# A change to a kernel

A Trainium2 kernel in Tile for eight cores. Each change is traced through the code before it is run; then its result is given, and at the end why.

## The inputs

From the reference program:

~~~python
kernel_name = 'mk_xattn_ffn_d2_seqx_r8_54e696'
~~~

The reference program's inputs, by name, type and shape, before any split over the cores:

~~~text
x: bfloat16 [32, 128, 128]
ctx_1024: bfloat16 [32, 128, 128]
L0_xattn_w_q: bfloat16 [128, 128]
L0_xattn_b_q: bfloat16 [128]
L0_xattn_w_k: bfloat16 [128, 128]
L0_xattn_b_k: bfloat16 [128]
L0_xattn_w_v: bfloat16 [128, 128]
L0_xattn_b_v: bfloat16 [128]
L0_xattn_w_o: bfloat16 [128, 128]
L0_xattn_b_o: bfloat16 [128]
L0_ffn_gate_w: bfloat16 [8, 128]
L0_ffn_expert_w: bfloat16 [8, 128, 128]
L1_xattn_Wq: bfloat16 [128, 128]
L1_xattn_bq: bfloat16 [128]
L1_xattn_Wk: bfloat16 [128, 128]
L1_xattn_bk: bfloat16 [128]
L1_xattn_Wv: bfloat16 [128, 128]
L1_xattn_bv: bfloat16 [128]
L1_xattn_Wo: bfloat16 [128, 128]
L1_xattn_bo: bfloat16 [128]
L1_ffn_router_w: bfloat16 [128, 8]
L1_ffn_gate_proj: bfloat16 [8, 128, 352]
L1_ffn_up_proj: bfloat16 [8, 128, 352]
L1_ffn_down_proj: bfloat16 [8, 352, 128]
~~~

## The kernel

This version passes the check below.

~~~python
import heapq
import numpy as np
import concourse.bass as bass
import concourse.tile as tile
from concourse import mybir
BF = mybir.dt.bfloat16
FH = mybir.dt.float16
F32 = mybir.dt.float32
U32 = mybir.dt.uint32
ACTF = mybir.ActivationFunctionType
ALU = mybir.AluOpType
PSUM = bass.MemoryType.PSUM
NB = 4
P = 128
H = 16
DH = 8
E = 8
F = 352
SCALE = float(1.0 / np.sqrt(8.0))
def input_shard_spec():
    ax = ("core_a", "core_b", "hbm")
    return {"x": (ax, None, None), "ctx_1024": (ax, None, None)}
def kernel(tc, ins, outs):
    nc = tc.nc
    out = outs[0]
    x_d, ctx_d = ins["x"], ins["ctx_1024"]
    hm = ((np.arange(P)[:, None] // DH) % 4 == np.arange(4)[None, :]).astype(np.float32)
    cst_d = nc.inline_tensor(np.concatenate([hm, np.tile(np.arange(8, dtype=np.float32), (P, 1))], axis=1), "c_f32")
    with (
        tc.tile_pool(name="const", bufs=1) as cp,
        tc.tile_pool(name="work", bufs=4) as wp,
        tc.tile_pool(name="ps", bufs=8, space=PSUM) as ps,
    ):
        def gen(shape, dt=F32):
            return ps.tile(shape, dt, name="g", tag="g")
        def wk(shape, dt, name, bufs=None):
            if bufs is None:
                return wp.tile(shape, dt, name=name, tag=name)
            return wp.tile(shape, dt, name=name, tag=name, bufs=bufs)
        cx = cp.tile([P, NB, P], BF, name="cx")
        nc.scalar.dma_start(out=cx[:], in_=ctx_d.rearrange("b t d -> t b d"))
        xb = cp.tile([P, NB, P], BF, name="xb")
        nc.sync.dma_start(out=xb[:], in_=x_d.rearrange("b t d -> t b d"))
        w0 = cp.tile([P, 4, P], BF, name="w0")
        names0 = ["L0_xattn_w_q", "L0_xattn_w_k", "L0_xattn_w_v", "L0_xattn_w_o"]
        nc.scalar.dma_start(out=w0[:, 1, :], in_=ins[names0[1]][:, :])
        cst = cp.tile([P, 12], F32, name="cst")
        nc.sync.dma_start(out=cst[:], in_=cst_d[:])
        hmask = cst[:, 0:4]
        iota8 = cst[:, 4:12]
        nc.sync.dma_start(out=w0[:, 0, :], in_=ins[names0[0]][:, :])
        nc.sync.dma_start(out=w0[:, 2, :], in_=ins[names0[2]][:, :])
        nc.sync.dma_start(out=w0[:, 3, :], in_=ins[names0[3]][:, :])
        bo = cp.tile([P, 2, P], BF, name="bo")
        nc.sync.dma_start(out=bo[:, 0, :], in_=ins["L0_xattn_b_o"][:].partition_broadcast(P))
        gw = cp.tile([E, P], BF, name="gw")
        nc.sync.dma_start(out=gw[:], in_=ins["L0_ffn_gate_w"][:, :])
        ew = cp.tile([P, E, P], BF, name="ew")
        nc.sync.dma_start(out=ew[:], in_=ins["L0_ffn_expert_w"].rearrange("e f h -> f e h"))
        w1 = cp.tile([P, 4, P], BF, name="w1")
        for i, n in enumerate(["L1_xattn_Wq", "L1_xattn_Wk", "L1_xattn_Wv", "L1_xattn_Wo"]):
            nc.sync.dma_start(out=w1[:, i, :], in_=ins[n][:, :])
        nc.sync.dma_start(out=bo[:, 1, :], in_=ins["L1_xattn_bo"][:].partition_broadcast(P))
        rw = cp.tile([P, E], BF, name="rw")
        nc.sync.dma_start(out=rw[:], in_=ins["L1_ffn_router_w"][:, :])
        wg = cp.tile([P, E * F + 32], BF, name="wg")
        wu = cp.tile([P, E * F + 32], BF, name="wu")
        nc.sync.dma_start(out=wg[:, :E * F].rearrange("d (e f) -> d e f", e=E),
                          in_=ins["L1_ffn_gate_proj"].rearrange("e d f -> d e f"))
        nc.sync.dma_start(out=wu[:, :E * F].rearrange("d (e f) -> d e f", e=E),
                          in_=ins["L1_ffn_up_proj"].rearrange("e d f -> d e f"))
        wd = cp.tile([P, E, 3, P], BF, name="wd")
        dn = ins["L1_ffn_down_proj"]
        nc.sync.dma_start(out=wd[:, :, 0, :], in_=dn[:, 0:128, :].rearrange("e f d -> f e d"))
        nc.sync.dma_start(out=wd[:, :, 1, :], in_=dn[:, 128:256, :].rearrange("e f d -> f e d"))
        nc.sync.dma_start(out=wd[:96, :, 2, :], in_=dn[:, 256:352, :].rearrange("e f d -> f e d"))
        if True:
            zero = cp.tile([P, 512], BF, name="zero")
            idb = cp.tile([P, P], BF, name="idb")
            idh = cp.tile([P, P], FH, name="idh")
            mhalf = cp.tile([P, NB], F32, name="mhalf")
            pb = cp.tile([P, 4], BF, name="pb")
            pbf = cp.tile([P, 4], F32, name="pbf")
            nc.vector.memset(zero[:], 0.0)
            nc.vector.memset(idb[:], 1.0)
            nc.vector.memset(mhalf[:], -0.5)
            nc.gpsimd.affine_select(out=idb[:], in_=idb[:], pattern=[[-1, P]], compare_op=ALU.is_equal, fill=0.0,
                                    base=0, channel_multiplier=1)
            for i, n in enumerate(["L0_xattn_b_q", "L0_xattn_b_v", "L1_xattn_bq", "L1_xattn_bv"]):
                nc.gpsimd.dma_start(out=pb[:, i:i + 1], in_=ins[n][:].unsqueeze(1))
            nc.vector.tensor_copy(idh[:], idb[:])
            warm = gen([P, 512])
            for _ in range(7):
                nc.tensor.matmul(warm[:], lhsT=zero[:, 0:P], rhs=zero[:], start=True, stop=True)
            cxT = cp.tile([P, NB, P], BF, name="cxT")
            w0T = cp.tile([P, 4, P], BF, name="w0T")
            W = [[w0T[:, i, :] for i in range(4)], [w1[:, i, :] for i in range(4)]]
            xn0 = cp.tile([P, NB, P], FH, name="xn0")
            xnT = cp.tile([P, NB, P], FH, name="xnT")
            mv0 = cp.tile([P, NB, 2], F32, name="mv0")
            rs0 = cp.tile([P, NB], F32, name="rs0")
            KT, V = [None] * 2, [None] * 2
            KT[0] = cp.tile([P, 4, NB * P], FH, name="ktm0")
            KT[1] = cp.tile([P, 4, NB * P], FH, name="ktm1")
            V[0] = cp.tile([P, NB, H, DH + 1], FH, name="v0")
            V[1] = cp.tile([P, NB, H, DH + 1], FH, name="v1")
            def stats0(b):
                st = wk([P, 6], F32, "st")
                nc.vector.bn_stats(out=st[:], in_=xb[:, b, :])
                nc.vector.bn_aggr(out=mv0[:, b, :], in_=st[:])
            def rstd0(b0, b1):
                nc.vector.tensor_scalar(rs0[:, b0:b1], mv0[:, b0:b1, 1], 1e-5, None, ALU.add)
                nc.gpsimd.tensor_tensor(rs0[:, b0:b1], rs0[:, b0:b1], mhalf[:, b0:b1], ALU.pow)
            def norm0(b):
                nc.vector.tensor_scalar(xn0[:, b, :], xb[:, b, :], mv0[:, b, 0:1], rs0[:, b:b + 1], ALU.subtract, ALU.mult)
            def transposed(src_aps, ident, dt):
                tp = gen([P, len(src_aps), P], dt)
                for i, s in enumerate(src_aps):
                    nc.tensor.transpose(tp[:, i, :], s, ident)
                return tp
            stats0(0)
            rstd0(0, 1)
            t_cx = transposed([cx[:, b, :] for b in range(NB)], idb[:], BF)
            nc.scalar.copy(cxT[:], t_cx[:])
            t_wk = transposed([w0[:, 1, :]], idb[:], BF)
            nc.vector.tensor_copy(w0T[:, 1:2, :], t_wk[:])
            t_wq = transposed([w0[:, 0, :]], idb[:], BF)
            nc.vector.tensor_copy(w0T[:, 0:1, :], t_wq[:])
            g_k = gen([P, NB * P])
            nc.tensor.matmul(g_k[:], lhsT=W[0][1], rhs=cxT[:].rearrange("p b t -> p (b t)"), start=True, stop=True)
            norm0(0)
            t_x0 = transposed([xn0[:, 0, :]], idh[:], FH)
            for j in range(2):
                nc.scalar.mul(KT[0][:, j, :], g_k[:], hmask[:, j:j + 1])
            for j in range(2, 4):
                nc.vector.tensor_scalar(KT[0][:, j, :], g_k[:], hmask[:, j:j + 1], None, ALU.mult)
                if j == 2:
                    nc.vector.tensor_copy(xnT[:, 0:1, :], t_x0[:])
            nc.gpsimd.tensor_copy(pbf[:, 0:2], pb[:, 0:2])
            for b in range(1, NB):
                stats0(b)
            rstd0(1, 4)
            t_wv = transposed([w0[:, 2, :]], idb[:], BF)
            nc.scalar.copy(w0T[:, 2:3, :], t_wv[:])
            t_wo = transposed([w0[:, 3, :]], idb[:], BF)
            def setup1():
                yield "P", 0.1
                nc.gpsimd.memset(V[0][:, :, :, DH:DH + 1], 1.0)
                g = gen([P, NB, H, DH])
                for b in range(NB):
                    nc.tensor.matmul(g[:, b, :, :].rearrange("p h d -> p (h d)"), lhsT=cxT[:, b, :], rhs=W[0][2],
                                     start=True, stop=True)
                for b in range(1, NB):
                    norm0(b)
                yield "V", 0.7
                t_x = transposed([xn0[:, b, :] for b in range(1, NB)], idh[:], FH)
                yield "P", 0.3
                nc.vector.tensor_copy(xnT[:, 1:NB, :], t_x[:])
                yield "V", 0.3
                nc.vector.tensor_copy(V[0][:, :, :, 0:DH], g[:])
                yield "V", 0.6
                nc.scalar.copy(w0T[:, 3:4, :], t_wo[:])
                yield "A", 0.2
            ewT = cp.tile([P, E, P], BF, name="ewT")
            gwT = cp.tile([P, E], BF, name="gwT")
            cmask = cp.tile([P, P], BF, name="cmask")
            def setup2():
                yield None, 2.0
                tp = gen([P, E], BF)
                nc.tensor.transpose(tp[:], gw[:], idb[:E, :E])
                nc.vector.tensor_copy(gwT[:], tp[:])
                nc.gpsimd.memset(cmask[:], 0.0)
                nc.gpsimd.affine_select(out=cmask[:], in_=cmask[:], pattern=[[1, P]], compare_op=ALU.is_ge, fill=-30000.0,
                                        base=0, channel_multiplier=-1)
                nc.gpsimd.tensor_copy(pbf[:, 2:4], pb[:, 2:4])
                nc.gpsimd.memset(wg[:, E * F:], 0.0)
                nc.gpsimd.memset(wu[:, E * F:], 0.0)
                yield "G", 1.0
                for k in range(2):
                    tp = gen([P, 4, P], BF)
                    for i in range(4):
                        nc.tensor.transpose(tp[:, i, :], ew[:, 4 * k + i, :], idb[:])
                    yield "P", 0.45
                    nc.vector.tensor_copy(ewT[:, 4 * k:4 * k + 4, :], tp[:])
                    yield "V", 0.33
                kt = cp.tile([P, NB * P], FH, name="kt1")
                g = gen([P, NB * P])
                nc.tensor.matmul(g[:], lhsT=W[1][1], rhs=cxT[:].rearrange("p b t -> p (b t)"), start=True, stop=True)
                yield "P", 0.43
                nc.scalar.copy(kt[:], g[:])
                yield "A", 0.48
                for j in range(4):
                    nc.vector.tensor_scalar(KT[1][:, j, :], kt[:], hmask[:, j:j + 1], None, ALU.mult)
                    yield "V", 0.26
                nc.gpsimd.memset(V[1][:, :, :, DH:DH + 1], 1.0)
                g = gen([P, NB, H, DH])
                for b in range(NB):
                    nc.tensor.matmul(g[:, b, :, :].rearrange("p h d -> p (h d)"), lhsT=cxT[:, b, :], rhs=W[1][2],
                                     start=True, stop=True)
                yield "P", 0.43
                nc.scalar.copy(V[1][:, :, :, 0:DH], g[:])
                yield "A", 0.48
            def layernorm(src, dst):
                st = wk([P, 6], F32, "st")
                nc.vector.bn_stats(out=st[:], in_=src)
                mv = wk([P, 2], F32, "mv")
                yield "V", 0.2
                nc.vector.bn_aggr(out=mv[:], in_=st[:])
                yield "V", 0.08
                rs = wk([P, 1], F32, "rs")
                nc.gpsimd.tensor_scalar(rs[:], mv[:, 1:2], 1e-5, None, ALU.add)
                nc.gpsimd.tensor_tensor(rs[:], rs[:], mhalf[:, 0:1], ALU.pow)
                yield "G", 0.78
                nc.vector.tensor_scalar(dst, src, mv[:, 0:1], rs[:], ALU.subtract, ALU.mult)
                yield "V", 0.3
            def attention(l, b, xT):
                q = gen([P, P])
                nc.tensor.matmul(q[:], lhsT=W[l][0], rhs=xT, start=True, stop=True)
                yield "P", 0.11
                qT = wk([P, P], FH, "qT")
                nc.vector.tensor_scalar(qT[:], q[:], pbf[:, 2 * l:2 * l + 1], None, ALU.add)
                yield "V", 0.26
                pr = wk([P, H, P], BF, "pr")
                for hf in range(2):
                    ss = []
                    for k in range(2):
                        s = gen([P, 4, P])
                        if l == 1:
                            nc.tensor.matmul(s[:], lhsT=idb[:], rhs=cmask[:].unsqueeze(1).broadcast_to([P, 4, P]),
                                             start=True, stop=False, skip_group_check=True)
                        ss.append(s)
                    for j in range(4):
                        for k in range(2):
                            r = slice(64 * hf + 32 * k, 64 * hf + 32 * k + 32)
                            nc.tensor.matmul(ss[k][:, j, :], lhsT=KT[l][r, j, b * P:(b + 1) * P], rhs=qT[r, :],
                                             start=(l == 0), stop=True, skip_group_check=True)
                    yield "P", 0.6 + 0.6 * l
                    for k in range(2):
                        g4 = 2 * hf + k
                        nc.scalar.activation(pr[:, 4 * g4:4 * g4 + 4, :], ss[k][:], ACTF.Exp, scale=SCALE)
                        yield "A", 0.48
                o = gen([P, H, DH + 1])
                for h in range(H):
                    nc.tensor.matmul(o[:, h, :], lhsT=pr[:, h, :], rhs=V[l][:, b, h, :], start=True, stop=True)
                yield "P", 0.43
                rc = wk([P, H], F32, "rc")
                nc.vector.reciprocal(rc[:], o[:, :, DH])
                on = wk([P, H, DH], FH, "on")
                nc.vector.tensor_tensor(on[:], o[:, :, 0:DH], rc[:].unsqueeze(2).broadcast_to([P, H, DH]), ALU.mult)
                yield "V", 0.5
                tp = gen([P, P], FH)
                nc.tensor.transpose(tp[:], on[:].rearrange("p h d -> p (h d)"), idh[:])
                yield "P", 0.11
                oT = wk([P, P], FH, "oT")
                nc.vector.tensor_scalar(oT[:], tp[:], pbf[:, 2 * l + 1:2 * l + 2], None, ALU.add)
                yield "V", 0.2
                y = gen([P, P])
                nc.tensor.matmul(y[:], lhsT=idb[:], rhs=bo[:, l, :], start=True, stop=False)
                if l == 0:
                    nc.tensor.matmul(y[:], lhsT=idb[:], rhs=xb[:, b, :], start=False, stop=False)
                nc.tensor.matmul(y[:], lhsT=oT[:], rhs=W[l][3], start=False, stop=True)
                yield "P", 0.33
                return y
            def transpose1(src, dst):
                tp = gen([P, P], FH)
                nc.tensor.transpose(tp[:], src, idh[:])
                yield "P", 0.11
                nc.scalar.copy(dst, tp[:])
                yield "A", 0.16
            def spread(w8, xn, dst):
                dg = wk([P, E, P], FH, "dg")
                for k in range(2):
                    nc.gpsimd.affine_select(out=dg[:, 4 * k:4 * k + 4, :], in_=w8[:, 4 * k:4 * k + 4].unsqueeze(2).broadcast_to([P, 4, P]),
                                            pattern=[[0, 4], [-1, P]], compare_op=ALU.is_equal, fill=0.0, base=0, channel_multiplier=1)
                yield "G", 1.16
                for k in range(2):
                    g = gen([P, 4, P])
                    nc.tensor.matmul(g[:].rearrange("p e t -> p (e t)"), lhsT=xn,
                                     rhs=dg[:, 4 * k:4 * k + 4, :].rearrange("p e t -> p (e t)"), start=True, stop=True)
                    yield "P", 0.43
                    if k == 0:
                        nc.scalar.copy(dst[:, 4 * k:4 * k + 4, :], g[:])
                        yield "A", 0.48
                    else:
                        nc.vector.tensor_copy(dst[:, 4 * k:4 * k + 4, :], g[:])
                        yield "V", 0.6
            x3 = cp.tile([P, NB, P], F32, name="x3")
            x3nT = cp.tile([P, NB, P], FH, name="x3nT")
            xw = [cp.tile([P, E, 2, P], FH, name="xw%d" % i) for i in range(2)]
            fin = cp.tile([P, NB, P], BF, name="fin")
            state = {"exp": 0, "router": 0}
            def batch(b):
                y = yield from attention(0, b, xnT[:, b, :])
                x1 = wk([P, P], F32, "x1")
                nc.scalar.copy(x1[:], y[:])
                xn = wk([P, P], FH, "xn")
                yield from layernorm(y[:], xn[:])
                xT = wk([P, P], FH, "xT")
                yield from transpose1(xn[:], xT[:])
                gs = gen([P, E])
                nc.tensor.matmul(gs[:], lhsT=xT[:], rhs=gwT[:], start=True, stop=True)
                yield "P", 0.05
                m8 = wk([P, 8], F32, "m8")
                nc.vector.max(out=m8[:], in_=gs[:])
                yield "V", 0.1
                i8 = wk([P, 8], U32, "i8")
                nc.vector.max_index(out=i8[:], in_max=m8[:], in_values=gs[:])
                yield "V", 0.1
                oh = wk([P, E], FH, "oh")
                nc.vector.tensor_tensor(oh[:], iota8, i8[:, 0:1].broadcast_to([P, E]), ALU.is_equal)
                yield "V", 0.1
                xe = wk([P, E, P], FH, "xe")
                yield from spread(oh[:], xn[:], xe)
                y = gen([P, P])
                nc.tensor.matmul(y[:], lhsT=xT[:], rhs=idh[:], start=True, stop=False)
                for e in range(E):
                    nc.tensor.matmul(y[:], lhsT=xe[:, e, :], rhs=ewT[:, e, :], start=False, stop=(e == E - 1))
                yield "P", 0.9
                x2 = wk([P, P], F32, "x2")
                nc.vector.tensor_tensor(x2[:], y[:], x1[:], ALU.add)
                yield "V", 0.2
                xn = wk([P, P], FH, "xn")
                yield from layernorm(x2[:], xn[:])
                xT = wk([P, P], FH, "xT")
                yield from transpose1(xn[:], xT[:])
                y = yield from attention(1, b, xT[:])
                nc.vector.tensor_tensor(x3[:, b, :], y[:], x2[:], ALU.add)
                yield "V", 0.2
                state["exp"] += 1
                xn = wk([P, P], FH, "xn")
                yield from layernorm(x3[:, b, :], xn[:])
                yield from transpose1(xn[:], x3nT[:, b, :])
                rs = gen([P, E])
                nc.tensor.matmul(rs[:], lhsT=x3nT[:, b, :], rhs=rw[:], start=True, stop=True)
                yield "P", 0.05
                m8 = wk([P, 8], F32, "m8")
                nc.vector.max(out=m8[:], in_=rs[:])
                yield "V", 0.1
                df = wk([P, 2], F32, "df")
                nc.vector.tensor_tensor(df[:, 0:1], m8[:, 0:1], m8[:, 1:2], ALU.subtract)
                nc.scalar.activation(df[:, 1:2], df[:, 0:1], ACTF.Tanh, scale=0.5)
                i8 = wk([P, 8], U32, "i8")
                nc.vector.max_index(out=i8[:], in_max=m8[:], in_values=rs[:])
                yield "V", 0.15
                oh2 = wk([P, 2, E], F32, "oh2")
                nc.vector.tensor_tensor(oh2[:], iota8.unsqueeze(1).broadcast_to([P, 2, E]),
                                        i8[:, 0:2].unsqueeze(2).broadcast_to([P, 2, E]), ALU.is_equal)
                hd = wk([P, 2, E], F32, "hd")
                yield "V", 0.1
                nc.vector.tensor_tensor(hd[:, 0, :], oh2[:, 0, :], oh2[:, 1, :], ALU.subtract)
                nc.vector.tensor_tensor(hd[:, 1, :], oh2[:, 0, :], oh2[:, 1, :], ALU.add)
                yield "V", 0.2
                w8f = wk([P, E], F32, "w8f")
                nc.vector.scalar_tensor_tensor(w8f[:], hd[:, 0, :], df[:, 1:2], hd[:, 1, :], ALU.mult, ALU.add)
                yield "V", 0.1
                w8 = wk([P, E], FH, "w8")
                nc.vector.tensor_scalar(w8[:], w8f[:], 0.5, None, ALU.mult)
                yield "V", 0.1
                yield from spread(w8[:], xn[:], xw[b // 2][:, :, b % 2, :])
                state["router"] += 1
            def moe(hf):
                while state["exp"] < NB or state["router"] < 2 * hf + 2:
                    yield None, 0.3
                xT = x3nT[:, 2 * hf:2 * hf + 2, :].rearrange("p b t -> p (b t)")
                pend = None
                y = None
                def down(u, hh):
                    for k in range(2):
                        e, i = divmod(2 * u + k, 3)
                        kk = 96 if i == 2 else 128
                        for t in range(2):
                            nc.tensor.matmul(y[:, t, :], lhsT=hh[:kk, k, 128 * t:128 * t + 128], rhs=wd[:kk, e, i, :],
                                             start=(u == 0 and k == 0 and t == 0), stop=(u == 11 and k == 1), skip_group_check=True)
                for u in range(12):
                    gp = gen([P, 2, 256])
                    for k in range(2):
                        e, i = divmod(2 * u + k, 3)
                        c = e * F + 128 * i
                        nc.tensor.matmul(gp[:, k, :], lhsT=wg[:, c:c + 128], rhs=xT, start=True, stop=True)
                    sg = wk([P, 2, 256], FH, "sg", 3)
                    nc.scalar.activation(sg[:], gp[:], ACTF.Silu)
                    up = gen([P, 2, 256])
                    for k in range(2):
                        e, i = divmod(2 * u + k, 3)
                        c = e * F + 128 * i
                        nc.tensor.matmul(up[:, k, :], lhsT=wu[:, c:c + 128],
                                         rhs=xw[hf][:, e, :, :].rearrange("p b t -> p (b t)"), start=True, stop=True)
                    yield "P", 0.55
                    hh = wk([P, 2, 256], FH, "hh", 4)
                    nc.vector.tensor_tensor(hh[:], up[:], sg[:], ALU.mult)
                    if pend is not None:
                        if y is None:
                            y = gen([P, 2, P])
                        down(*pend)
                        yield "P", 0.3
                    pend = (u, hh)
                down(*pend)
                nc.vector.tensor_tensor(fin[:, 2 * hf:2 * hf + 2, :], y[:], x3[:, 2 * hf:2 * hf + 2, :], ALU.add)
            free = {"P": 0.0, "A": 0.0, "V": 0.0, "G": 0.0, None: 0.0}
            heap = [(0.0, 8, setup1()), (0.0, 9, setup2())] + [(2.4 * b, b, batch(b)) for b in range(NB)] + [(1.0, 10, moe(0)), (1.0, 11, moe(1))]
            heapq.heapify(heap)
            while heap:
                t, k, gen_ = heapq.heappop(heap)
                try:
                    e, dt = next(gen_)
                except StopIteration:
                    continue
                if e == "P":
                    dt *= 0.6
                done = (t if e is None else max(t, free[e])) + dt
                free[e] = done
                heapq.heappush(heap, (done + 0.17, k, gen_))
        every = cp.tile([P, 8, NB * P], BF, name="every")
        with tc.collective(replica_groups=[list(range(8))], shared_outs=[every[:]], sems=1) as cc:
            (recv,) = cc.sems
            cc.remote_dma_broadcast_einops(every[:], fin[:].rearrange("p b d -> p (b d)"), remote_sem=recv, repeat="R p f -> S p R f")
            cc.wait_inc(recv, 16, acquire=[every[:]])
        nc.sync.dma_start(out=out.rearrange("(r b) t d -> t r b d", r=8),
                          in_=every[:].rearrange("p r (b d) -> p r b d", b=NB))
~~~

## The check

Each version is built for the chip and then run in the instruction-level simulator with its race detector on. The run must end, and the outputs must be finite and agree with the reference within bounds. A version can fail by a data race, a semaphore race, a deadlock, NaN or inf, wrong values, a read of memory that it has not written, or a refusal by the build. The simulator fills memory that was never written with NaN and refuses most reads of bytes that still belong to an earlier tile. Tile gives a tile its slot at its first write; tiles of one tag take their slots in the order in which the code first writes them, while other ready work may be reordered; a deadlock over slots is found when the kernel is built.

## Change 1, to the kernel above

~~~diff
--- before.py
+++ after.py
@@ -216,13 +216,17 @@
             def attention(l, b, xT):
                 q = gen([P, P])
                 nc.tensor.matmul(q[:], lhsT=W[l][0], rhs=xT, start=True, stop=True)
-                yield "P", 0.11
+                yield "P", 0.06
                 qT = wk([P, P], FH, "qT")
-                nc.vector.tensor_scalar(qT[:], q[:], pbf[:, 2 * l:2 * l + 1], None, ALU.add)
-                yield "V", 0.26
+                if l == 0:
+                    nc.vector.tensor_scalar(qT[:], q[:], pbf[:, 2 * l:2 * l + 1], None, ALU.add)
+                    yield "V", 0.26
+                else:
+                    nc.scalar.activation(qT[:], q[:], ACTF.Identity, bias=pbf[:, 2 * l:2 * l + 1])
+                    yield "A", 0.25
                 pr = wk([P, H, P], BF, "pr")
+                ss = []
                 for hf in range(2):
-                    ss = []
                     for k in range(2):
                         s = gen([P, 4, P])
                         if l == 1:
@@ -232,17 +236,18 @@
                     for j in range(4):
                         for k in range(2):
                             r = slice(64 * hf + 32 * k, 64 * hf + 32 * k + 32)
-                            nc.tensor.matmul(ss[k][:, j, :], lhsT=KT[l][r, j, b * P:(b + 1) * P], rhs=qT[r, :],
+                            nc.tensor.matmul(ss[2 * hf + k][:, j, :], lhsT=KT[l][r, j, b * P:(b + 1) * P], rhs=qT[r, :],
                                              start=(l == 0), stop=True, skip_group_check=True)
-                    yield "P", 0.6 + 0.6 * l
-                    for k in range(2):
-                        g4 = 2 * hf + k
-                        nc.scalar.activation(pr[:, 4 * g4:4 * g4 + 4, :], ss[k][:], ACTF.Exp, scale=SCALE)
-                        yield "A", 0.48
-                o = gen([P, H, DH + 1])
-                for h in range(H):
-                    nc.tensor.matmul(o[:, h, :], lhsT=pr[:, h, :], rhs=V[l][:, b, h, :], start=True, stop=True)
-                yield "P", 0.43
+                    yield ("P", 0.4 + 0.5 * l) if hf == 0 else ("P", 0.4 + 0.5 * l, "bg")
+                o = None
+                for g4 in range(4):
+                    nc.scalar.activation(pr[:, 4 * g4:4 * g4 + 4, :], ss[g4][:], ACTF.Exp, scale=SCALE)
+                    yield ("A", 0.48, "run") if g4 < 3 else ("A", 0.48)
+                    if o is None:
+                        o = gen([P, H, DH + 1])
+                    for h in range(4 * g4, 4 * g4 + 4):
+                        nc.tensor.matmul(o[:, h, :], lhsT=pr[:, h, :], rhs=V[l][:, b, h, :], start=True, stop=True)
+                    yield ("P", 0.12) if g4 == 3 else ("P", 0.12, "bg")
                 rc = wk([P, H], F32, "rc")
                 nc.vector.reciprocal(rc[:], o[:, :, DH])
                 on = wk([P, H, DH], FH, "on")
@@ -250,40 +255,34 @@
                 yield "V", 0.5
                 tp = gen([P, P], FH)
                 nc.tensor.transpose(tp[:], on[:].rearrange("p h d -> p (h d)"), idh[:])
-                yield "P", 0.11
-                oT = wk([P, P], FH, "oT")
-                nc.vector.tensor_scalar(oT[:], tp[:], pbf[:, 2 * l + 1:2 * l + 2], None, ALU.add)
-                yield "V", 0.2
                 y = gen([P, P])
                 nc.tensor.matmul(y[:], lhsT=idb[:], rhs=bo[:, l, :], start=True, stop=False)
                 if l == 0:
                     nc.tensor.matmul(y[:], lhsT=idb[:], rhs=xb[:, b, :], start=False, stop=False)
+                yield "P", 0.18
+                oT = wk([P, P], FH, "oT")
+                if l == 0:
+                    nc.vector.tensor_scalar(oT[:], tp[:], pbf[:, 2 * l + 1:2 * l + 2], None, ALU.add)
+                    yield "V", 0.2
+                else:
+                    nc.scalar.activation(oT[:], tp[:], ACTF.Identity, bias=pbf[:, 2 * l + 1:2 * l + 2])
+                    yield "A", 0.25
                 nc.tensor.matmul(y[:], lhsT=oT[:], rhs=W[l][3], start=False, stop=True)
-                yield "P", 0.33
+                yield "P", 0.06
                 return y
             def transpose1(src, dst):
                 tp = gen([P, P], FH)
                 nc.tensor.transpose(tp[:], src, idh[:])
-                yield "P", 0.11
+                yield "P", 0.06
                 nc.scalar.copy(dst, tp[:])
                 yield "A", 0.16
-            def spread(w8, xn, dst):
+            def diagonals(w8):
                 dg = wk([P, E, P], FH, "dg")
                 for k in range(2):
                     nc.gpsimd.affine_select(out=dg[:, 4 * k:4 * k + 4, :], in_=w8[:, 4 * k:4 * k + 4].unsqueeze(2).broadcast_to([P, 4, P]),
                                             pattern=[[0, 4], [-1, P]], compare_op=ALU.is_equal, fill=0.0, base=0, channel_multiplier=1)
-                yield "G", 1.16
-                for k in range(2):
-                    g = gen([P, 4, P])
-                    nc.tensor.matmul(g[:].rearrange("p e t -> p (e t)"), lhsT=xn,
-                                     rhs=dg[:, 4 * k:4 * k + 4, :].rearrange("p e t -> p (e t)"), start=True, stop=True)
-                    yield "P", 0.43
-                    if k == 0:
-                        nc.scalar.copy(dst[:, 4 * k:4 * k + 4, :], g[:])
-                        yield "A", 0.48
-                    else:
-                        nc.vector.tensor_copy(dst[:, 4 * k:4 * k + 4, :], g[:])
-                        yield "V", 0.6
+                    yield ("G", 0.58, "run") if k == 0 else ("G", 0.58)
+                return dg
             x3 = cp.tile([P, NB, P], F32, name="x3")
             x3nT = cp.tile([P, NB, P], FH, name="x3nT")
             xw = [cp.tile([P, E, 2, P], FH, name="xw%d" % i) for i in range(2)]
@@ -293,6 +292,7 @@
                 y = yield from attention(0, b, xnT[:, b, :])
                 x1 = wk([P, P], F32, "x1")
                 nc.scalar.copy(x1[:], y[:])
+                yield "A", 0.16, "bg"
                 xn = wk([P, P], FH, "xn")
                 yield from layernorm(y[:], xn[:])
                 xT = wk([P, P], FH, "xT")
@@ -302,20 +302,31 @@
                 yield "P", 0.05
                 m8 = wk([P, 8], F32, "m8")
                 nc.vector.max(out=m8[:], in_=gs[:])
-                yield "V", 0.1
+                yield "V", 0.08
                 i8 = wk([P, 8], U32, "i8")
                 nc.vector.max_index(out=i8[:], in_max=m8[:], in_values=gs[:])
-                yield "V", 0.1
+                ys = wk([P, E, P], FH, "xe")
+                yv = []
+                for k in range(2):
+                    g = gen([P, 4, P])
+                    nc.tensor.matmul(g[:].rearrange("p e t -> p (e t)"), lhsT=xT[:],
+                                     rhs=ewT[:, 4 * k:4 * k + 4, :].rearrange("p e t -> p (e t)"), start=True, stop=True)
+                    yv.append(g)
+                yield "P", 0.43, "bg"
+                yield "V", 0.08
                 oh = wk([P, E], FH, "oh")
                 nc.vector.tensor_tensor(oh[:], iota8, i8[:, 0:1].broadcast_to([P, E]), ALU.is_equal)
-                yield "V", 0.1
-                xe = wk([P, E, P], FH, "xe")
-                yield from spread(oh[:], xn[:], xe)
+                yield "V", 0.08
+                nc.scalar.copy(ys[:, 0:4, :], yv[0][:])
+                yield "A", 0.48, "bg"
+                nc.vector.tensor_copy(ys[:, 4:8, :], yv[1][:])
+                yield "V", 0.6, "bg"
+                dg = yield from diagonals(oh[:])
                 y = gen([P, P])
-                nc.tensor.matmul(y[:], lhsT=xT[:], rhs=idh[:], start=True, stop=False)
+                nc.tensor.matmul(y[:], lhsT=idh[:], rhs=xn[:], start=True, stop=False)
                 for e in range(E):
-                    nc.tensor.matmul(y[:], lhsT=xe[:, e, :], rhs=ewT[:, e, :], start=False, stop=(e == E - 1))
-                yield "P", 0.9
+                    nc.tensor.matmul(y[:], lhsT=dg[:, e, :], rhs=ys[:, e, :], start=False, stop=(e == E - 1))
+                yield "P", 0.5
                 x2 = wk([P, P], F32, "x2")
                 nc.vector.tensor_tensor(x2[:], y[:], x1[:], ALU.add)
                 yield "V", 0.2
@@ -335,28 +346,40 @@
                 yield "P", 0.05
                 m8 = wk([P, 8], F32, "m8")
                 nc.vector.max(out=m8[:], in_=rs[:])
-                yield "V", 0.1
+                yield "V", 0.08
+                i8 = wk([P, 8], U32, "i8")
+                nc.vector.max_index(out=i8[:], in_max=m8[:], in_values=rs[:])
                 df = wk([P, 2], F32, "df")
                 nc.vector.tensor_tensor(df[:, 0:1], m8[:, 0:1], m8[:, 1:2], ALU.subtract)
+                yield "V", 0.2
                 nc.scalar.activation(df[:, 1:2], df[:, 0:1], ACTF.Tanh, scale=0.5)
-                i8 = wk([P, 8], U32, "i8")
-                nc.vector.max_index(out=i8[:], in_max=m8[:], in_values=rs[:])
-                yield "V", 0.15
+                yield "A", 0.1, "bg"
                 oh2 = wk([P, 2, E], F32, "oh2")
                 nc.vector.tensor_tensor(oh2[:], iota8.unsqueeze(1).broadcast_to([P, 2, E]),
                                         i8[:, 0:2].unsqueeze(2).broadcast_to([P, 2, E]), ALU.is_equal)
                 hd = wk([P, 2, E], F32, "hd")
+                nc.gpsimd.tensor_tensor(hd[:, 0, :], oh2[:, 0, :], oh2[:, 1, :], ALU.subtract)
+                nc.gpsimd.tensor_tensor(hd[:, 1, :], oh2[:, 0, :], oh2[:, 1, :], ALU.add)
                 yield "V", 0.1
-                nc.vector.tensor_tensor(hd[:, 0, :], oh2[:, 0, :], oh2[:, 1, :], ALU.subtract)
-                nc.vector.tensor_tensor(hd[:, 1, :], oh2[:, 0, :], oh2[:, 1, :], ALU.add)
-                yield "V", 0.2
+                yield "G", 0.35
                 w8f = wk([P, E], F32, "w8f")
                 nc.vector.scalar_tensor_tensor(w8f[:], hd[:, 0, :], df[:, 1:2], hd[:, 1, :], ALU.mult, ALU.add)
-                yield "V", 0.1
                 w8 = wk([P, E], FH, "w8")
                 nc.vector.tensor_scalar(w8[:], w8f[:], 0.5, None, ALU.mult)
-                yield "V", 0.1
-                yield from spread(w8[:], xn[:], xw[b // 2][:, :, b % 2, :])
+                yield "V", 0.3
+                dg = yield from diagonals(w8[:])
+                for k in range(2):
+                    g = gen([P, 4, P])
+                    nc.tensor.matmul(g[:].rearrange("p e t -> p (e t)"), lhsT=xn[:],
+                                     rhs=dg[:, 4 * k:4 * k + 4, :].rearrange("p e t -> p (e t)"), start=True, stop=True)
+                    yield "P", 0.22
+                    dst = xw[b // 2][:, 4 * k:4 * k + 4, b % 2, :]
+                    if k == 0:
+                        nc.scalar.copy(dst, g[:])
+                        yield "A", 0.48, "bg"
+                    else:
+                        nc.vector.tensor_copy(dst, g[:])
+                        yield "V", 0.6
                 state["router"] += 1
             def moe(hf):
                 while state["exp"] < NB or state["router"] < 2 * hf + 2:
@@ -402,14 +425,12 @@
             while heap:
                 t, k, gen_ = heapq.heappop(heap)
                 try:
-                    e, dt = next(gen_)
+                    e, dt, *kind = next(gen_)
                 except StopIteration:
                     continue
-                if e == "P":
-                    dt *= 0.6
                 done = (t if e is None else max(t, free[e])) + dt
                 free[e] = done
-                heapq.heappush(heap, (done + 0.17, k, gen_))
+                heapq.heappush(heap, (t if kind == ["bg"] else done if kind == ["run"] else done + 0.17, k, gen_))
         every = cp.tile([P, 8, NB * P], BF, name="every")
         with tc.collective(replica_groups=[list(range(8))], shared_outs=[every[:]], sems=1) as cc:
             (recv,) = cc.sems
~~~

### Trace

**Step 1. The diff, hunk by hunk.**
- `attention`, start: the qT bias-add goes to ScalarE for l=1 (`Identity`, bias from `pbf`); `ss` now collects four "g" tiles, indexed `ss[2 * hf + k]`.
- `attention`, middle: the exps are gathered into a `g4` loop, and `o` matmuls follow each exp for four heads; yields gain "bg" and "run" kinds.
- `attention`, end: `y` takes its bias and residual matmuls before `oT`; `oT` for l=1 goes to ScalarE.
- `transpose1`: yield time only. `spread` becomes `diagonals`, which returns `dg` (tag "dg").
- `batch`, layer 0: `ys` (tag "xe") = xT.T @ ewT, in two "g" tiles `yv`; then `dg` as lhsT with `ys` as rhs.
- `batch`, layer 1: max_index moved up, `hd` moved to GpSimd, spread inlined.
- The heap loop: `e, dt, *kind`, no 0.6 factor, re-push time depends on kind.

**Step 2. PSUM slots.** Tag "g" has 8 bank-sized slots. Does any holder's release need a later tile of that tag? `ss` needs only its exp; `o` needs exps of tiles that already hold slots; `tp` needs `oT`, and `y` is first written right after `tp`; `yv` needs only the copies to `ys`. Moe's `y` spans later tiles, at most two of eight slots. No cycle appears.

**Step 3. Work slots.** `pr`, `xn`, `dg`, `xe`, `oT`, `x1`, `x2` have 4 buffers, and four batches each keep at most one live. `dg` and `ys` are [128, 8, 128] fp16, 2048 bytes per partition, as `dg` and `xe` were. Space does not grow.

**Step 4. Operand legality.** `hd` on GpSimd reads `oh2` and writes SBUF, with no PSUM operand. The `Identity` activations read PSUM `q` and `tp` and write SBUF, with a [P,1] fp32 bias. ScalarE and VectorE may read PSUM. Nothing is refused here.

**Step 5. Layer 0 algebra.** `dg[t', e, t]` equals w8[t', e] when t' = t. As lhsT it gives out[t, :] = sum over e of oh[t, e] * ys[t, e, :], where `ys[t, e, :]` is xn[t] @ ewT[:, e, :]. `lhsT=idh, rhs=xn` gives xn itself, the same residual as xT.T @ idh. The values agree in form.

**Step 6. The emission order.** Generators emit instructions in heap order, so dependencies on tiles filled by `setup1` and `setup2` follow the order in which their lines are reached. Does batch 0 still reach each use after the write? `o` reads `V[l][:, b, h, :]`; its data is written by `nc.vector.tensor_copy(V[0][:, :, :, 0:DH], g[:])` in `setup1`, after three yields that precede the copy's own emission plus the initial one. The heap has to be run by hand with the new times.

- (0, batch 0): q; P 0.06, done 0.06, pushed at 0.23.
- (0, setup1): first yield P 0.1 only; done 0.16, pushed at 0.33. (0, setup2): None 2.0, pushed at 2.17.
- (0.23, batch 0): qT; V 0.26, done 0.49, pushed at 0.66.
- (0.33, setup1): the ones memset, V matmuls into `g`, norms; V 0.7, done 1.19, pushed at 1.36.
- (0.66, batch 0): hf=0 scores; P 0.4, done 1.06, pushed at 1.23.
- (1.0, both moe): None 0.3, pushed at 1.47.
- (1.23, batch 0): hf=1 scores; P 0.4 "bg", free P = 1.63, pushed back at 1.23.
- (1.23, batch 0): exp g4=0; A 0.48 "run", done 1.71, pushed at 1.71.
- (1.36, setup1): `t_x` transposes; P 0.3, max(1.36, 1.63) + 0.3 = 1.93, pushed at 2.10.
- (1.47, both moe): pushed at 1.94.
- (1.71, batch 0): `o` is created and heads 0 to 3 are emitted, reading `V[0][:, 0, 0..3, :]`.

At that point `setup1` waits at 2.10, where it emits only the `xnT` copy. That yields V 0.3, done 2.40, pushed at 2.57. The copy into `V[0]` is emitted at 2.57.

**Step 7. Continuing the same trace.** After heads 0 to 3, "bg" returns batch 0 at 1.71; exp g4=1 ends at 2.19 and "run" pushes it there. At 2.19 heads 4 to 7 are emitted, still before 2.57. Exp g4=2 ends at 2.67, so heads 8 to 15 come after the copy. So eight of sixteen heads of batch 0 read `V[0]` early.

**Step 8. Could another line fill those bytes first?** `V[0]` is a `const` tile with one buffer. Before 1.71 only `nc.gpsimd.memset(V[0][:, :, :, DH:DH + 1], 1.0)` has written it, covering column 8. Columns 0 to 7 have no earlier writer. The matmul reads all nine as rhs. Tile tracks a read followed by a write as a WAR, so the copy is held behind the matmul; it does not move ahead. Reordering ready work cannot close this.

**Step 9. Check against the earlier times.** With the old yields, `setup1` emitted the `V[0]` copy at about 2.19, while batch 0 was only at its second exp (1.85) and reached `o` after both halves, past 2.5. The old order held because `o` followed all four exps with 0.17 added after each yield. The new early `o` at 1.71 loses it.

**Step 10. Other cross-generator reads.** `w0T[:, 3]` is copied at about 3.34 (2.57, V 0.6 from free V 2.40, plus 0.17). Batch 0's exp g4=3 ends at 3.15 and it resumes at 3.32, with several yields still to go before `W[0][3]` is read. That use lies after the copy. `xnT[:, 1]` is copied at 2.10, before batch 1 starts at 2.4.

**Step 11. Weighing.** The slot, legality and algebra questions closed. The `V[0]` read is fixed in the emitted program, on every schedule. Its bytes were never written, so the simulator's NaN fill stands there; NaN downstream would be the consequence. The forecast is failure by a read of unwritten memory at the first `o` matmuls of batch 0, layer 0.

Verdict before the run: it reads memory that it has not written, or goes out of bounds (chance of passing: 4 in 100).

### Result

The version read memory that it had not written, or went out of bounds.

~~~text
concourse.bass_interp.WorkerFailure: Worker process crashed during simulation: 1 (exit code 1), 2 (exit code 1), 3 (exit code 1), 4 (exit code 1), 5 (exit code 1), 6 (exit code 1), 7 (exit code 1), 8 (exit code 1)
Worker 1 raised RuntimeError: Attempt to read data for sbuf tensor v0_167 (id: 32) accessed memory that's partially uninitialized
(The other workers' errors are in this exception's `raised`, and on stderr.)
~~~

## Trying a fix

Steps 6 to 8 found it: v0_167 in the message is V[0], partially uninitialized because only column 8 is set when heads 0 to 7 are emitted. The copy must be emitted earlier. Readers of w0T, gwT, ewT, KT[1] and V[1] likewise rely on modelled times, so they get gates.

~~~diff
--- before.py
+++ after.py
@@ -144,4 +144,8 @@
             nc.scalar.copy(w0T[:, 2:3, :], t_wv[:])
             t_wo = transposed([w0[:, 3, :]], idb[:], BF)
+            ready = set()
+            def until(key):
+                while key not in ready:
+                    yield None, 0.1
             def setup1():
                 yield "P", 0.1
@@ -153,4 +157,5 @@
                 for b in range(1, NB):
                     norm0(b)
+                nc.vector.tensor_copy(V[0][:, :, :, 0:DH], g[:])
                 yield "V", 0.7
                 t_x = transposed([xn0[:, b, :] for b in range(1, NB)], idh[:], FH)
@@ -158,7 +163,7 @@
                 nc.vector.tensor_copy(xnT[:, 1:NB, :], t_x[:])
                 yield "V", 0.3
-                nc.vector.tensor_copy(V[0][:, :, :, 0:DH], g[:])
                 yield "V", 0.6
                 nc.scalar.copy(w0T[:, 3:4, :], t_wo[:])
+                ready.add("wo")
                 yield "A", 0.2
             ewT = cp.tile([P, E, P], BF, name="ewT")
@@ -184,4 +189,5 @@
                     nc.vector.tensor_copy(ewT[:, 4 * k:4 * k + 4, :], tp[:])
                     yield "V", 0.33
+                ready.add("ew")
                 kt = cp.tile([P, NB * P], FH, name="kt1")
                 g = gen([P, NB * P])
@@ -200,4 +206,5 @@
                 yield "P", 0.43
                 nc.scalar.copy(V[1][:, :, :, 0:DH], g[:])
+                ready.add("l1")
                 yield "A", 0.48
             def layernorm(src, dst):
@@ -215,4 +222,6 @@
                 yield "V", 0.3
             def attention(l, b, xT):
+                if l == 1:
+                    yield from until("l1")
                 q = gen([P, P])
                 nc.tensor.matmul(q[:], lhsT=W[l][0], rhs=xT, start=True, stop=True)
@@ -268,4 +277,5 @@
                     nc.scalar.activation(oT[:], tp[:], ACTF.Identity, bias=pbf[:, 2 * l + 1:2 * l + 2])
                     yield "A", 0.25
+                yield from until("wo")
                 nc.tensor.matmul(y[:], lhsT=oT[:], rhs=W[l][3], start=False, stop=True)
                 yield "P", 0.06
@@ -298,4 +308,5 @@
                 xT = wk([P, P], FH, "xT")
                 yield from transpose1(xn[:], xT[:])
+                yield from until("ew")
                 gs = gen([P, E])
                 nc.tensor.matmul(gs[:], lhsT=xT[:], rhs=gwT[:], start=True, stop=True)
~~~

The V[0] copy is now emitted in the step that starts at 0.33, well before the first o matmul at 1.71, and the yields of setup1 keep their times. The gates wait only for setup steps that need no batch, so they end. No tile is added. What remains is a slot cycle that step 2 missed, or a value fault that the NaN read hid; neither shows in the printed code. Chance of passing: 88 in 100.

The patched version passed the check.

The pass confirms that moving the `V[0]` copy cures the unwritten read; the patched version was not run on a chip. "The copy must be emitted earlier" is false: a gate before `o` would also do. "What remains is a slot cycle that step 2 missed" is wrong too: change 1 was built and reached the simulator, so step 2 had missed none. The printed gates do not cover `V[0]`, so they could not have cured the failure without the move. The patch gives up having the `xnT` copy ahead of the `V[0]` copy in the code. Batches 1 to 3 still read `xnT` by modelled times, 2.10 against 2.4, and could use a gate.

## Why change 1 failed

The deciding rule, from the code and Tile's tracking, is that a read emitted before its producer gets no RAW edge; the later copy becomes a WAR and is held behind the read. With the old yields `o` was emitted only at about 4.88, so timing estimates alone protected these lines. A chip would be harmed too (not run): the emitted order makes the matmul read whatever bytes SBUF held.

The trace in hindsight. The forecast was right, and by the real cause. Steps 6 and 7 decided it, and a recount of the heap gives the same values, as it does for the old times in step 9. Step 8 holds as well. Step 11's remark that NaN downstream would be the consequence did not come about: the simulator stopped at the read itself. Step 10 is incomplete: `gwT`, `ewT`, `KT[1]` and `V[1]`, all filled by `setup2`, were not timed, nor were `cmask` and `pbf[:, 2:4]`. A deadlock over slots is found when the kernel is built, and the first version was built, so step 2's finding was borne out before the patch. The first run could not settle the algebra of step 5, since it stopped at the read. The patched version keeps that algebra and passed, which bears step 5 out. It gates the readers of all of these, so its pass does not show whether their order would have held without the gates.

To carry over. When a change retimes, splits or moves work across yields in a kernel whose emission order comes from a heap of estimated times, replay the heap and check that the bytes of each read from a tile shared between generators are written by lines emitted before it, or gate the read on those lines.
